# A change to a kernel

A Trainium2 kernel in Tile. Each change is traced through the code before it is run; then its result is given, and at the end why.

## The inputs

From the reference program:

~~~python
kernel_name = 'mk_gnn_ffn_d2_gnn_r16_6a7632'
~~~

The reference program's inputs, by name, type and shape:

~~~text
x: float32 [3125, 256]
src: int32 [50000]
dst: int32 [50000]
L0_gnn_W: float32 [256, 512]
L0_gnn_b: float32 [256]
L0_ffn_Wg: float32 [8, 256]
L0_ffn_bg: float32 [8]
L0_ffn_W1: float32 [8, 1024, 256]
L0_ffn_b1: float32 [8, 1024]
L0_ffn_W2: float32 [8, 256, 1024]
L0_ffn_b2: float32 [8, 256]
L1_gnn_W1: float32 [256, 256]
L1_gnn_W2: float32 [256, 256]
L1_gnn_b: float32 [256]
L1_ffn_router_w: float32 [8, 256]
L1_ffn_w1: float32 [8, 256, 256]
L1_ffn_b1: float32 [8, 256]
L1_ffn_w2: float32 [8, 256, 256]
L1_ffn_b2: float32 [8, 256]
~~~

## The kernel

This version passes the check below. Parts that the changes do not touch are left out, as marked.

~~~python
from contextlib import ExitStack
import concourse.bass as bass
import concourse.tile as tile
from concourse import mybir
from concourse.masks import make_identity
from concourse._compat import with_exitstack
F32 = mybir.dt.float32
F16 = mybir.dt.float16
BF16 = mybir.dt.bfloat16
I32 = mybir.dt.int32
AF = mybir.ActivationFunctionType
OP = mybir.AluOpType
AX = mybir.AxisListType
P = 128
D = 256
N = 3125
T = (N + P - 1) // P
LAST = N - (T - 1) * P
E = 50000
LA = 1
CD = (E + P - 1) // P
GE = 31
# ... lines 23 to 28 stand in the diff
KC = 416
NE = 8
H = 1024
# ... lines 32 to 38 stand in the diff
SHORT = (24, 16)
ROOM = [u * P - s for u, s in zip(UNITS, SHORT)]
SX = 2
XS = 12
def tokens(h):
    t0, t1 = HALVES[h]
    return min(t1 * P, N) - t0 * P
def extra(h):
    each = tokens(h) - ROOM[h]
    return max(min(-(-each // (SX * P)) * m, (2 * tokens(h) - m * (ROOM[h] - SX * P + 1)) // (SX * P))
               for m in range(1, NE + 1))
assert max(extra(h) for h in range(2)) <= XS
W = 4
GT = P // W
GW = (T * GT + P - 1) // P
SG = GT // 2
B = 32
NB = (E - P) // B + 2
BL = (E + B - 1) // B
def groups(n, size, first=0):
    return [(a, min(a + size, n)) for a in range(first, n, size)]
def run(steps):
    while True:
        try:
            next(steps)
        except StopIteration as end:
            return end.value
def pairs(ap, n):
    return ap[:, :, None, :].to_broadcast([P, ap.shape[1], n // 2, 2])
def in_pairs(ap):
    return ap.rearrange("p m (n i) -> p m n i", i=2)
def broadcast_rows(ap, n):
    return bass.AP(tensor=ap.tensor, offset=ap.offset, ap=[[0, P], [1, n]])
@with_exitstack
def gnn_ffn_kernel(ctx: ExitStack, tc: tile.TileContext, x, src_a, src_d, dst_d, dst_row,
                   gW, gb, fWg, fbg, fW1, fb1, fW2, fb2,
                   hW1, hW2, hb, rW, mw1, mb1, mw2, mb2, out):
    nc = tc.nc
    PSUM = bass.MemoryType.PSUM
    const = ctx.enter_context(tc.tile_pool(name="const", bufs=1))
    keep = ctx.enter_context(tc.tile_pool(name="keep", bufs=1))
    small = ctx.enter_context(tc.tile_pool(name="small", bufs=2))
    psum = ctx.enter_context(tc.tile_pool(name="psum", bufs=2, space=PSUM))
    dram = ctx.enter_context(tc.tile_pool(name="dram", bufs=1, space=bass.MemoryType.DRAM))
    def bank(shape, dtype, tag, bufs=2):
        return psum.tile(shape, dtype, tag=tag, name=tag, bufs=bufs)
    ENGINES = {mybir.EngineType.PE, mybir.EngineType.DVE, mybir.EngineType.Activation,
               mybir.EngineType.Pool, mybir.EngineType.SP}
    in_order = ExitStack()
    in_order.enter_context(tc.manual_schedule(engines=ENGINES))
    X = keep.tile([P, T, D], F32)
    si_all = keep.tile([P, CD], I32)
    nc.sync.dma_start(out=si_all, in_=src_d)
    for a, b in groups(T - 1, 6):
        nc.sync.dma_start(out=X[:, a:b, :], in_=x[a * P:b * P, :].rearrange("(t p) d -> p t d", p=P))
    di_all = keep.tile([P, CD], I32)
    nc.sync.dma_start(out=di_all, in_=dst_d)
    iota_i = const.tile([P, KC], I32)
    nc.gpsimd.iota(iota_i, pattern=[[1, KC]], base=0, channel_multiplier=0)
    ident = const.tile([P, P], F32)
    make_identity(nc, ident)
    lanei = const.tile([P, 1], I32)
    nc.gpsimd.iota(lanei, pattern=[[0, 1]], base=0, channel_multiplier=1 << 12)
    wexp = const.tile([P, GE], I32)
    nc.gpsimd.iota(wexp, pattern=[[8, GE]], base=3, channel_multiplier=0)
    nodei = const.tile([P, T], I32)
    nc.gpsimd.iota(nodei, pattern=[[P, T]], base=0, channel_multiplier=1)
    rowi = const.tile([P, 2], I32)
    nc.gpsimd.iota(rowi, pattern=[[1, 2]], base=0, channel_multiplier=2)
    upwardi = const.tile([P, NE], I32)
    nc.gpsimd.iota(upwardi, pattern=[[-1, NE]], base=NE, channel_multiplier=0)
    before_f = const.tile([P, NE, NE], F32)
    nc.gpsimd.memset(before_f, 1.0)
    nc.gpsimd.affine_select(out=before_f, in_=before_f, compare_op=OP.is_gt, fill=0.0, base=0,
                            pattern=[[1, NE], [-1, NE]], channel_multiplier=0)
    upper = const.tile([P, P], F32)
    nc.gpsimd.memset(upper, 1.0)
    nc.gpsimd.affine_select(out=upper, in_=upper, compare_op=OP.is_gt, fill=0.0, base=0,
                            pattern=[[1, P]], channel_multiplier=-1)
    eps = const.tile([P, 1], F32)
    nc.vector.memset(eps, EPS)
    zero_b = const.tile([P, 2 * D], BF16)
    nc.vector.memset(zero_b, 0.0)
    zeros = zero_b.bitcast(F32)
    nc.vector.memset(X[:, T - 1, :], 0.0)
    nc.sync.dma_start(out=X[:LAST, T - 1, :], in_=x[(T - 1) * P:, :])
    nf = (BL + P - 1) // P
    fi = keep.tile([P, nf], I32)
    nc.vector.memset(fi, 1 << 20)
    iota_f = const.tile([P, KC], F32)
    iota_h = const.tile([P, KC], F16)
    iota_b = const.tile([P, P], BF16)
    before = const.tile([P, NE, NE], BF16)
# ... lines 132 to 137 stand in the diff
    upward = const.tile([P, NE], F32)
    real = const.tile([P, 1], F32)
    node = const.tile([P, T], F32)
    def constants():
        nc.vector.tensor_copy(iota_f, iota_i)
        nc.vector.tensor_copy(iota_h, iota_i)
        nc.vector.tensor_copy(iota_b, iota_i[:, :P])
# ... lines 145 to 151 stand in the diff
        nc.vector.tensor_copy(upward, upwardi)
        nc.vector.tensor_scalar(real, row2[:, 0:1], float(2 * LAST), None, OP.is_lt)
        nc.vector.tensor_copy(node, nodei)
    of_first = ExitStack()
    fconst = of_first.enter_context(tc.tile_pool(name="fconst", bufs=1, side="right", reuse_waits="tile"))
    gWo = fconst.tile([P, KD, D + 2 * NE], F32)
    nc.scalar.dma_start(out=gWo[:, :, :D], in_=gW[:D, :].rearrange("(k p) o -> p k o", p=P))
    gWn = fconst.tile([P, KD, D + NE], F32)
    nc.scalar.dma_start(out=gWn[:, :, :D], in_=gW[D:, :].rearrange("(k p) o -> p k o", p=P))
    gbc = fconst.tile([P, KD], F32)
    nc.scalar.dma_start(out=gbc, in_=bass.AP(tensor=gb.tensor, offset=gb.offset, ap=[[1, P], [P, KD]]))
    gbt = fconst.tile([P, D], F32)
    nc.scalar.dma_start(out=gbt, in_=broadcast_rows(gb, D))
    fWgt = const.tile([P, KD, NE], F32)
    nc.scalar.dma_start(out=fWgt, in_=fWg.rearrange("(k p) e -> p k e", p=P))
    fbgt = const.tile([P, NE], F32)
    nc.scalar.dma_start(out=fbgt, in_=broadcast_rows(fbg, NE))
    nc.scalar.dma_start(out=fi[:, :nf - 1], in_=bass.AP(tensor=dst_row.tensor, offset=dst_row.offset,
                                                        ap=[[B, P], [B * P, nf - 1]]))
    nc.scalar.dma_start(out=fi[:BL - (nf - 1) * P, nf - 1:],
                        in_=bass.AP(tensor=dst_row.tensor, offset=dst_row.offset + (nf - 1) * B * P,
                                    ap=[[B, BL - (nf - 1) * P], [1, 1]]))
    hW1t = const.tile([P, KD, D], F32)
    nc.scalar.dma_start(out=hW1t, in_=hW1.rearrange("(k p) o -> p k o", p=P))
    hW2t = const.tile([P, KD, D], F32)
    nc.scalar.dma_start(out=hW2t, in_=hW2.rearrange("(k p) o -> p k o", p=P))
    hbt = const.tile([P, D], F32)
    nc.scalar.dma_start(out=hbt, in_=broadcast_rows(hb, D))
    rWt = const.tile([P, KD, NE], F32)
    nc.scalar.dma_start(out=rWt, in_=rW.rearrange("(k p) e -> p k e", p=P))
    wtab = dram.tile([NB, 2, P], I32, name="wtab")
    deg = keep.tile([P, T], F32)
    has = keep.tile([P, T], F32)
    nbr = keep.tile([P, T], I32)
    chunk = keep.tile([P, T], I32)
    def clear_steps(ytab):
        rows = ytab.shape[0]
        whole = rows // P
        cleared = ytab[:whole * P, :].rearrange("(p r) d -> p r d", p=P)
        for a, b in groups(whole, 8):
            nc.sync.dma_start(out=cleared[:, a:b, :], in_=zeros[:, None, :].to_broadcast([P, b - a, D]))
            yield
        if rows > whole * P:
            nc.sync.dma_start(out=ytab[whole * P:, :], in_=zeros[:rows - whole * P, :])
    def tables(h, layer, by_place=False, adds=False):
        rows = (FIXED[h] + XS * SX if by_place else HALVES[h][1] - HALVES[h][0]) * P
        return (dram.tile([rows, D], F32, name=f"xtab{layer}{h}{int(by_place)}"),
                dram.tile([2 * tokens(h), D], F32, name=f"ytab{layer}{h}") if not adds else None)
    tabs1 = [tables(h, 1) for h in range(2)]
    etab = dram.tile([CD, 2, P], F32, name="etab")
    ztab = dram.tile([T * P, D + NE], F32, name="ztab")
    mvx = fconst.tile([P, T, 2], F32)
    dev = fconst.tile([P, T], F32)
    gates = fconst.tile([P, 2, NE], F32)
# ... lines 206 to 211 stand in the diff
        nc.vector.bn_stats(st, src)
        nc.vector.bn_aggr(mv[:, t, :], st)
    def root(mv, t0, t1):
# ... lines 215 to 221 stand in the diff
        WT = pool.tile([P, 2, KD, KD, P], F32, name="WT", bufs=1)
        for w, W in enumerate((gWo, gWn)):
            pt = bank([P, KD, KD, P], F32, "tr")
            for k in range(KD):
                for o in range(KD):
                    nc.tensor.transpose(pt[:, k, o, :], W[:, k, o * P:(o + 1) * P], ident)
            nc.scalar.copy(WT[:, w], pt)
        nc.scalar.copy(gWo[:, :, D + NE:], fWgt)
        yield
        yield
        for w, W in enumerate((gWo, gWn)):
            pg = bank([P, KD, NE], F32, "y")
            for k in range(KD):
                for o in range(KD):
                    nc.tensor.matmul(pg[:, k, :], WT[:, w, k, o, :], fWgt[:, o, :], start=(o == 0),
                                     stop=(o == KD - 1))
            nc.scalar.copy(W[:, :, D:D + NE], pg)
            yield
        ps = bank([P, 2, NE], F32, "y")
        for k in range(KD):
            nc.tensor.matmul(ps[:, 0, :], ones_f, fWgt[:, k, :], start=(k == 0), stop=(k == KD - 1))
        for k in range(KD):
            nc.tensor.matmul(ps[:, 1, :], gbc[:, k:k + 1].to_broadcast([P, P]), fWgt[:, k, :], start=(k == 0),
                             stop=(k == KD - 1))
        nc.scalar.copy(gates, ps)
    turning, ready = {}, {}
    def turn_x(t):
        if t < T:
            pt = bank([P, KD, P], F32, "tr")
            for k in range(KD):
                nc.tensor.transpose(pt[:, k, :], ready[t][:, k * P:(k + 1) * P], ident)
            nc.scalar.copy(hT[:, t], pt)
    def times_w(pool, t):
        if 0 <= t < T:
            po = bank([P, D + NE], F32, "y")
            for k in range(KD):
                nc.tensor.matmul(po, hT[:, t, k, :], gWn[:, k, :], start=(k == 0), stop=(k == KD - 1))
            if t % 2 == 0:
                turning["z"] = pool.tile([P, 2, D + NE], F32, name="zs", bufs=4)
            nc.scalar.copy(turning["z"][:, t % 2, :], po)
            if t % 2 or t == T - 1:
                a = t - t % 2
                nc.sync.dma_start(out=ztab[a * P:(t + 1) * P, :].rearrange("(t p) d -> p t d", p=P),
                                  in_=turning["z"][:, :t + 1 - a, :])
    of_norm = ExitStack()
    xp = of_norm.enter_context(tc.tile_pool(name="front", bufs=1, side="right", reuse_waits="tile"))
    def norm_x(t):
        if t < T:
            ready[t] = xp.tile([P, D], F32, name="xn", bufs=15)
            normed_by_act(ready[t], X[:, t, :], mvx, t)
    def plus_bias(engine, t):
        engine.tensor_add(X[:, t, :], X[:, t, :], gbt)
    with tc.tile_pool(name="edges", bufs=2, reuse_waits="tile") as ep:
        WR = NB // 120
        assert WR * 120 == NB
        wrows = ep.tile([120, WR, 2, P], I32, bufs=1)
        for i, a in enumerate((src_a, dst_row)):
            def edges(first, dims):
                return bass.AP(tensor=a.tensor, offset=a.offset + first, ap=dims + [[1, P]])
            nc.sync.dma_start(out=wrows[:119, :, i, :], in_=edges(0, [[WR * B, 119], [B, WR]]))
            nc.sync.dma_start(out=wrows[119:, :WR - 1, i, :], in_=edges(119 * WR * B, [[1, 1], [B, WR - 1]]))
            nc.sync.dma_start(out=wrows[119:, WR - 1, i, :], in_=edges(E - P, [[1, 1]]))
        clears = [c for h in range(2) for c in (clear_steps(tabs1[h][1]),)]
        iota_2 = ep.tile([P, P], BF16, bufs=1)
        nc.vector.tensor_copy(iota_2, iota_i[:, :P])
        nc.vector.tensor_scalar(wexp, wexp, 23, None, OP.logical_shift_left)
        wb = ep.tile([P, GE, 2], BF16, bufs=1)
        nc.vector.tensor_copy(wb, wexp.bitcast(F32)[:, :, None].to_broadcast([P, GE, 2]))
        qi = ep.tile([P, NG * GE], I32, bufs=1)
        nc.vector.memset(qi[:, CD:], 0)
        ri = ep.tile([P, NG * GE], I32, bufs=1)
        nc.vector.memset(ri[:, CD:], -1)
        nc.vector.tensor_scalar(qi[:, :CD], si_all, P - 1, None, OP.bitwise_and)
        nc.vector.tensor_scalar(ri[:, :CD], si_all, 7, None, OP.arith_shift_right)
        qb = ep.tile([P, NG * GE, 2], BF16, bufs=1)
        nc.vector.tensor_copy(qb, qi[:, :, None].to_broadcast([P, NG * GE, 2]))
        rb = ep.tile([P, NG * GE, 2], BF16, bufs=1)
        nc.vector.tensor_copy(rb, ri[:, :, None].to_broadcast([P, NG * GE, 2]))
        sums = ep.tile([P, NG, 2, T], F32, bufs=1)
        hots = {}
        def one_hots(g):
            if g < NG:
                a, b = g * GE, (g + 1) * GE
                hot = ep.tile([P, GE, P], BF16, name="hot", bufs=3)
                nc.vector.tensor_tensor(in_pairs(hot), pairs(qb[:, a:b], P),
                                        in_pairs(iota_2[:, None, :].to_broadcast([P, GE, P])), OP.is_equal)
                tiles = ep.tile([P, GE, 2, TP], BF16, name="tiles", bufs=3)
                nc.vector.tensor_tensor(in_pairs(tiles[:, :, 0, :]), pairs(rb[:, a:b], TP),
                                        in_pairs(iota_2[:, None, :TP].to_broadcast([P, GE, TP])), OP.is_equal)
                nc.vector.tensor_tensor(in_pairs(tiles[:, :, 1, :]), in_pairs(tiles[:, :, 0, :]), pairs(wb, TP),
                                        OP.mult)
                hots[g] = hot, tiles
        sf = ep.tile([P, CD], F32, bufs=1)
        df = ep.tile([P, CD], F32, bufs=1)
        parts_e = groups(CD, P)
        def edge_rows(a, b):
            pe = bank([P, 2, P], F32, "y")
            nc.tensor.transpose(pe[:b - a, 0, :], sf[:, a:b], ident)
            nc.tensor.transpose(pe[:b - a, 1, :], df[:, a:b], ident)
# ... lines 321 to 370 stand in the diff
            if g >= lag:
                turn_x(g - lag)
                times_w(xp, g - lag - 1)
            if g % 2 == 0 and g:
                for t in (g - 2, g - 1):
                    norm_x(t)
                    plus_bias(nc.gpsimd, t)
            if g == NG - 2:
# ... lines 379 to 396 stand in the diff
        nc.vector.tensor_scalar(group, lasti, 8, None, OP.logical_shift_right)
        nc.vector.tensor_scalar(lasti, lasti, 255, None, OP.bitwise_and)
        nc.vector.tensor_scalar(lasti, lasti, -3.0, 0.0, OP.add, OP.max)
        nc.vector.tensor_scalar(lasti, lasti, 3, None, OP.logical_shift_right)
        nc.vector.scalar_tensor_tensor(chunk, group, float(GE), lasti, OP.mult, OP.add)
# ... lines 402 to 407 stand in the diff
                plus_bias(nc.gpsimd, t - 1)
            turn_x(t - NG + BESIDE)
            times_w(xp, t - NG + BESIDE - 1)
        for t in range(T + 1 - NG + BESIDE, T + 1):
            turn_x(t)
            times_w(xp, t - 1)
        nc.scalar.activation(deg, deg, AF.Sqrt)
        assert not any(next(c, 1) is None for c in clears)
    of_norm.close()
    def norm_stats(get, tiles_, tag, mv=None):
        n = len(tiles_)
        if mv is None:
            mv = small.tile([P, T, 2], F32, tag="mv" + tag, name="mv" + tag)
        for i, t in enumerate(tiles_):
            st = small.tile([P, 6], F32, tag="st", name="st", bufs=4)
            nc.vector.bn_stats(st, get(t))
            nc.vector.bn_aggr(mv[:, i, :], st)
        nc.scalar.activation(mv[:, :n, 1], mv[:, :n, 1], AF.Sqrt, bias=eps)
        nc.vector.reciprocal(mv[:, :n, 1], mv[:, :n, 1])
        return mv
    def normed(dst, src, mv, i):
        nc.vector.tensor_scalar(dst, src, mv[:, i, 0:1], mv[:, i, 1:2], OP.subtract, OP.mult)
    def last_edges(gp, t, bufs):
        er = gp.tile([P, 2, P], F32, name="er", bufs=bufs)
        nc.gpsimd.indirect_dma_start(
            out=er.rearrange("p i l -> p (i l)"), out_offset=None, in_=etab.rearrange("c i l -> c (i l)"),
            in_offset=bass.IndirectOffsetOnAxis(ap=chunk[:, t:t + 1], axis=0))
        return er
    def pick_edge(pick, i, er, t):
        nc.vector.scalar_tensor_tensor(pick[:, i, :], er[:, 0, :], node[:, t:t + 1], er[:, 1, :],
                                       OP.is_equal, OP.mult)
    def neighbours(gp, pick, t0, t1):
        pmax = gp.tile([P, 5], F32, name="pmax", bufs=2)
        nc.vector.tensor_reduce(pmax[:, :t1 - t0], pick[:, :t1 - t0], AX.X, OP.max)
        nc.vector.tensor_copy(nbr[:, t0:t1], pmax[:, :t1 - t0])
        nc.vector.tensor_scalar(nbr[:, t0:t1], nbr[:, t0:t1], (1 << 12) - 1, None, OP.bitwise_and)
    def near_z(gp, t, bufs):
        z = gp.tile([P, D + NE], F32, name="near", bufs=bufs)
        nc.gpsimd.indirect_dma_start(
            out=z, out_offset=None, in_=ztab,
            in_offset=bass.IndirectOffsetOnAxis(ap=nbr[:, t:t + 1], axis=0))
        return z
    def plus_own(t, by_act):
        po = bank([P, D + 2 * NE], F32, "big")
        own = po[:, :D]
        for k in range(KD):
            nc.tensor.matmul(po, hT[:, t, k, :], gWo[:, k, :], start=(k == 0), stop=(k == KD - 1 and not by_act))
        if by_act:
            nc.tensor.matmul(own, ident, X[:, t, :], start=False, stop=True)
            nc.scalar.copy(X[:, t, :], own)
            nc.scalar.copy(extra[:, t, :], po[:, D:])
        else:
            nc.vector.tensor_add(X[:, t, :], X[:, t, :], own)
            nc.vector.tensor_copy(extra[:, t, :], po[:, D:])
    def gate_of_own(gp, t0, t1):
        shape = [P, t1 - t0, NE]
        mine = pre[:, t0:t1]
        part = gp.tile([P, HALVES[0][1], NE], F32, name="part")[:, :t1 - t0]
        nc.vector.tensor_tensor(mine, extra[:, t0:t1, NE:], dev[:, t0:t1, None].to_broadcast(shape), OP.mult)
        nc.vector.tensor_tensor(part, mvx[:, t0:t1, 0:1].to_broadcast(shape),
                                gates[:, 0:1, :].to_broadcast(shape), OP.mult)
        nc.vector.tensor_add(mine, mine, part)
        nc.vector.tensor_add(mine, mine, extra[:, t0:t1, :NE])
        nc.vector.tensor_add(mine, mine, gates[:, 1:2, :].to_broadcast(shape))
    def plus_near(t, z):
        nc.vector.scalar_tensor_tensor(X[:, t, :], z[:, :D], has[:, t:t + 1], X[:, t, :], OP.mult, OP.add)
        nc.vector.scalar_tensor_tensor(pre[:, t, :], z[:, D:], has[:, t:t + 1], pre[:, t, :], OP.mult, OP.add)
    def gate_of_norm(gp, t0, t1):
        shape = [P, t1 - t0, NE]
        mine = pre[:, t0:t1]
        part = gp.tile([P, HALVES[0][1], NE], F32, name="part")[:, :t1 - t0]
        nc.vector.tensor_tensor(part, mv2[:, t0:t1, 0:1].to_broadcast(shape),
                                gates[:, 0:1, :].to_broadcast(shape), OP.mult)
        nc.vector.tensor_sub(mine, mine, part)
        nc.vector.tensor_tensor(mine, mine, mv2[:, t0:t1, 1:2].to_broadcast(shape), OP.mult)
        nc.vector.tensor_tensor(mine, mine, fbgt[:, None, :].to_broadcast(shape), OP.add)
    def store_rows(xtab, h, t0, t1, xn):
        first = HALVES[h][0]
        nc.sync.dma_start(out=xtab[(t0 - first) * P:(t1 - first) * P, :].rearrange("(t p) d -> p t d", p=P),
                          in_=xn[:, :t1 - t0, :])
    def rank_steps(rp, rank, score, a, b):
# ... lines 489 to 493 left out
        nc.vector.tensor_tensor(beat, other, mine, OP.is_gt)
# ... lines 495 to 500 left out
        nc.vector.tensor_reduce(rank[:, a:b], beat, AX.X, OP.add)
# ... lines 502 to 514 left out
    class Scores:
# ... lines 516 to 521 left out
        def exps(self):
            high = self.rp.tile([P, self.n], F32, name="high")
            nc.vector.tensor_reduce(high, self.score, AX.X, OP.max)
# ... lines 525 to 533 left out
    def route_steps(r, rp, h, pl, layer, sc=None):
        t0, t1 = HALVES[h]
        n = t1 - t0
        stride, room = float(UNITS[h] * P), float(ROOM[h])
# ... lines 538 to 541 left out
        if softmax_first:
# ... lines 543 to 545 left out
            nc.vector.tensor_reduce(total, sc.ex, AX.X, OP.add)
# ... lines 547 to 551 left out
        if r.by_expert:
# ... lines 553 to 555 left out
            nc.vector.tensor_reduce(lowest, back, AX.X, OP.max)
# ... lines 557 to 576 left out
        nc.vector.tensor_tensor_scan(flat, ones_f[:, 0:1].to_broadcast([P, NE * n]), count, 0.0,
# ... lines 578 to 586 left out
        nc.vector.tensor_scalar(shift, iota_f[:, :NE], stride, None, OP.mult)
# ... lines 588 to 599 left out
        r.last = keep.tile([P, NE], F32, tag=f"last{layer}{h}", name="last")
        nc.vector.tensor_tensor_scan(r.last, ones_f[:, :NE], extras, 0.0, OP.mult, OP.add)
        r.over = r.last[0:1, NE - 1:]
        yield
        away = rp.tile([P, NE], F32, name="away")
        nc.vector.tensor_sub(away, r.last, extras)
        nc.vector.tensor_scalar(away, away, float(SX * P), FIXED[h] * P - 0.5, OP.mult, OP.add)
# ... lines 607 to 615 left out
        nc.vector.tensor_tensor(past, place, stop[:, :, None].to_broadcast([P, NE, n]), OP.is_gt)
# ... lines 617 to 623 left out
        for i in range(2):
# ... lines 625 to 627 left out
            nc.vector.tensor_reduce(r.at[:, i, :], got, AX.X, OP.add)
        yield
        r.weight = keep.tile([P, 2, n], F32, tag=f"weight{layer}{h}", name="weight")
        if t1 == T:
            none = rp.tile([P, 1], F32, name="none")
            nc.vector.tensor_scalar(none, real, -float(1 << 15), float(1 << 15), OP.mult, OP.add)
# ... lines 634 to 643 left out
        nc.vector.tensor_reduce(total, comb, AX.X, OP.add)
# ... lines 645 to 648 left out
        for i in range(2):
            got = rp.tile([P, n, NE], F32, name="got")
            nc.vector.tensor_mul(got, one[i], comb)
            nc.vector.tensor_reduce(r.weight[:, i, :], got, AX.X, OP.add)
# ... lines 653 to 655 left out
        elif layer == 1:
            r.weight_x = keep.tile([P, 2, n], F32, tag=f"weightx{h}", name="weight_x")
            nc.vector.scalar_tensor_tensor(r.weight_x, r.at, FIXED[h] * P - 0.5, r.weight, OP.is_gt, OP.mult)
        yield
    def list_steps(r, rp, h, layer, c0, c1):
        t0, t1 = HALVES[h]
# ... lines 662 to 671 left out
        nc.vector.tensor_scalar(cb, qi[:, :, :, None].to_broadcast([P, 2, n, 2]), -float(c0), None, OP.add)
# ... lines 673 to 684 left out
        parts = [(i, a, b) for i in range(2) for a, b in groups(n, r.part)]
# ... lines 686 to 689 left out
        for i, a, b in parts:
# ... lines 691 to 715 left out
        nc.vector.tensor_scalar(low, pt[:, 1, :], -float(2 * P), None, OP.add)
        which = rp.tile([P, nl], F32, name="which")
        nc.vector.scalar_tensor_tensor(which, pt[:, 0, :], float(2 * P), low, OP.mult, OP.add)
# ... lines 719 to 723 left out
        if not r.adds:
            none = rp.tile([P, nl], F32, name="no")
            nc.vector.tensor_scalar(none, pt[:, 0, :], 0.5, float(1 << 20), OP.is_lt, OP.mult)
            nc.vector.tensor_tensor(put, which, none, OP.max)
            r.lists[c0, c1] = (take, put)
        else:
            step = rp.tile([P, nl], F32, name="step")
            spare = spares[h][:, c0:c1]
            nc.vector.scalar_tensor_tensor(step, take, float(t0 * P), spare, OP.add, OP.subtract)
            nc.vector.scalar_tensor_tensor(step, pt[:, 0, :], 0.5, step, OP.is_gt, OP.mult)
            nc.vector.tensor_tensor(put, step, spare, OP.add)
            mine = keep.tile([P, nl], F32, tag=f"mine{h}{c0}", name="mine")
            nc.vector.tensor_reduce(mine, pt[:, 2:, :].rearrange("p k c -> p c k"), AX.X, OP.add)
            r.lists[c0, c1] = (take, put, mine)
        r.done = True
    def extra_sets(rp, h, r, layer):
        past = rp.tile([1, XS, NE], F32, name="xpast")
        nc.vector.tensor_tensor(past, iota_f[0:1, :XS, None].to_broadcast([1, XS, NE]),
                                r.last[0:1, None, :].to_broadcast([1, XS, NE]), OP.is_ge)
        who = rp.tile([1, XS], F32, name="who")
        nc.vector.tensor_reduce(who, past, AX.X, OP.add)
        r.expert = keep.tile([1, XS], I32, tag=f"expert{layer}{h}", name="expert")
        nc.vector.tensor_scalar(r.expert, who, float(NE - 1), None, OP.min)
        for _ in list_steps(r, rp, h, layer, FIXED[h], FIXED[h] + XS * SX):
            pass
    def score_steps(sp, h, t0, t1, pl, Wt, xtab, also=None, kept=None, queue=nc.sync):
        first = HALVES[h][0]
        mv = norm_stats(lambda t: X[:, t, :], list(range(t0, t1)), "x")
        yield
        xn = kept if kept is not None else sp.tile([P, 5 if t1 - t0 > 1 else 1, D], F32, name="xn5" if t1 - t0 > 1 else "xn1")
        for t in range(t0, t1):
            normed(xn[:, t - t0, :], X[:, t, :], mv, t - t0)
# ... lines 756 to 800 left out
    def experts(fp, sets, routed, tabs, weights, nh, act, beside=(), fresh=False, loaded=None, now=None,
# ... lines 802 to 818 left out
        def expert(k):
            h, e, x = sets[k]
            if x is None:
                return slice(e, e + 1)
            if (h, x) not in who:
# ... lines 824 to 828 left out
                who.update({(h, i): v for i, v in zip(mine, regs)})
# ... lines 830 to 854 left out
        def turn(k):
            if k < len(sets):
                n = units(k)[1]
                many, last = rows(k)
                while len(taken.get(k, ())) < n:
# ... lines 860 to 862 left out
                for i in range(KD):
                    px = bank([P, max(UNITS) * P], F32, "tr")
                    for j in range(n):
                        m = last if j == n - 1 else P
# ... lines 867 to 870 left out
        with tc.manual_schedule(engines=ENGINES):
# ... lines 872 to 881 left out
            for k, (h, e, x) in enumerate(sets):
# ... lines 883 to 889 left out
                for c in range(nh):
# ... lines 891 to 896 left out
                    nc.scalar.activation(hid[:, c, :many], ph[:, :many], act, bias=bt[:, 0, c:c + 1])
# ... lines 898 to 902 left out
                for j in range(n):
# ... lines 904 to 921 left out
                    else:
                        nc.scalar.activation(y[:m], y[:m], AF.Identity, scale=to[2][:m])
# ... lines 924 to 935 left out
    def results(fp, h, ytab, t0, t1, bufs=2):
# ... lines 937 to 954 left out
        for t0, t1 in groups(HALVES[h][1], 2, HALVES[h][0]):
# ... lines 956 to 970 left out
    def windows():
        with tc.tile_pool(name="windows", bufs=1, reuse_waits="tile") as wp:
# ... lines 973 to 981 left out
            for j in range(nf + 1):
                if j < nf:
                    less[j] = wp.tile([P, GW * P], BF16, name="less", bufs=3)
                    nc.vector.tensor_scalar(less[j], first, ff[:, j:j + 1], None, OP.is_gt)
# ... lines 986 to 996 left out
            nc.vector.tensor_scalar(begin_i, begin, float(NB - 1), None, OP.min)
# ... lines 998 to 1033 left out
            nc.vector.scalar_tensor_tensor(lowf, low, -float(W), of, OP.add, OP.mult)
            for r in range(W):
                same = wp.tile([P, GW, P], F32)
                nc.vector.tensor_scalar(same, lowf, float(r - W), None, OP.is_equal)
                yield
                nc.vector.tensor_reduce(into[:, :, r], same, AX.X, OP.add)
# ... lines 1040 to 1048 left out
    def total_in(sp, into):
# ... lines 1050 to 1054 left out
        nc.vector.tensor_scalar(some_in, degin, 0.5, None, OP.is_gt)
        all_in = sp.tile([P, 1], F32, name="all_in")
        nc.vector.tensor_reduce(all_in, degin, AX.X, OP.add)
# ... lines 1058 to 1060 left out
        nc.tensor.matmul(pa, all_in, ones_f[:, 0:1], start=True, stop=True)
        yield
        nc.vector.tensor_scalar(missed, pa, -1.0, float(E), OP.mult, OP.add)
        yield
    def count_edges(hp, t0, t1):
# ... lines 1066 to 1068 left out
        def make(i):
            if i < 2 * t1:
                mine = slice(i * n, (i + 1) * n)
# ... lines 1072 to 1101 left out
    assert FIXED[1] * P <= placed.shape[0]
# ... lines 1103 to 1105 left out
    with tc.tile_pool(name="ffn", bufs=2, reuse_waits="tile") as fp:
# ... lines 1107 to 1112 left out
        with tc.tile_pool(name="gnn", bufs=2, reuse_waits="tile") as gp:
# ... lines 1114 to 1120 left out
            def near(t0, t1):
                for t in range(t0, t1):
                    plus_near(t, near_z(gp, t, 8))
                    stat(X[:, t, :], mv2, t)
            def finish(t0, t1):
                scales(mv2, t0, t1)
# ... lines 1127 to 1147 left out
            root(mv2, 0, 5)
# ... lines 1149 to 1156 left out
            root(mv2, 5, 10)
# ... lines 1158 to 1162 left out
            root(mv2, 10, n)
# ... lines 1164 to 1168 left out
            for k in range(2):
                for part in range(2):
                    load_weights(fp, weights1, HC, slice(k, k + 1), loaded1[k], part)
# ... lines 1172 to 1181 left out
            assert not others
        def first_layer_rest():
            with tc.tile_pool(name="gnn_b", bufs=2, reuse_waits="tile") as gp:
# ... lines 1185 to 1211 left out
                for t0, t1 in spans:
                    for t in range(t0, t1):
                        plus_near(t, z[t])
                        stat(X[:, t, :], mv2, t)
# ... lines 1216 to 1219 left out
                    root(mv2, t0, t1)
# ... lines 1221 to 1230 left out
        def beside_first():
            yield from first_layer_rest()
            of_edges.close()
            with tc.tile_pool(name="route", bufs=1, reuse_waits="tile") as rp:
# ... lines 1235 to 1238 left out
            with tc.tile_pool(name="onehots", bufs=2, reuse_waits="tile") as hp:
# ... lines 1240 to 1258 left out
        kp = ctx.enter_context(tc.tile_pool(name="parts", bufs=1, side="right", reuse_waits="tile"))
        cp = ctx.enter_context(tc.tile_pool(name="comb1", bufs=2, side="right", reuse_waits="tile"))
        stats = kp.tile([P, T, 2], F32)
        parts = kp.tile([P, T, 3, D], BF16)
        def combine_and_split(h):
            spans = groups(HALVES[h][1], 2, HALVES[h][0])
            ahead = []
            for g, (t0, t1) in enumerate(spans):
# ... lines 1267 to 1274 left out
                mv = stats[:, t0:t1, :]
                for i in range(t1 - t0):
                    st = small.tile([P, 6], F32, tag="st", name="st", bufs=4)
                    nc.vector.bn_stats(st, X[:, t0 + i, :])
                    nc.vector.bn_aggr(mv[:, i, :], st)
                nc.scalar.activation(mv[:, :, 1], mv[:, :, 1], AF.Sqrt, bias=eps)
                yield
                yield
                scale = small.tile([P, 5], F32, name="scale")
                nc.vector.reciprocal(mv[:, :, 1], mv[:, :, 1])
                nc.vector.tensor_mul(scale[:, :t1 - t0], mv[:, :, 1], deg[:, t0:t1])
                lines = []
                for t in range(t0, t1):
                    line = cp.tile([P, D], F32, name="line")
                    nc.vector.tensor_scalar(line, X[:, t, :], mv[:, t - t0, 0:1], scale[:, t - t0:t - t0 + 1],
                                            OP.subtract, OP.mult)
                    nc.scalar.copy(parts[:, t, 0, :], line)
# ... lines 1292 to 1295 left out
                for t in range(t0, t1):
                    rest = cp.tile([P, D], F32, name="rest")
                    nc.vector.tensor_sub(rest, lines[t - t0], parts[:, t, 0, :])
                    nc.scalar.copy(parts[:, t, 1, :], rest)
# ... lines 1300 to 1302 left out
                for t in range(t0, t1):
                    nc.gpsimd.tensor_sub(parts[:, t, 2, :], rests[t - t0], parts[:, t, 1, :])
# ... lines 1305 to 1314 left out
    def dense_steps(gp, t, s, feat, some, emb, sq):
# ... lines 1316 to 1334 left out
        junk = gp.tile([P, D], F32, name="junk", bufs=1)
        yield
        nc.scalar.activation(junk, emb, AF.Square, accum_out=sq)
# ... lines 1338 to 1361 left out
    def to_the_end():
# ... lines 1363 to 1366 left out
        gp = finishing.enter_context(tc.tile_pool(name="prod", bufs=1, reuse_waits="tile"))
        sp = finishing.enter_context(tc.tile_pool(name="score2", bufs=1, reuse_waits="tile"))
        with tc.tile_pool(name="ahead2", bufs=2, reuse_waits="tile") as ap2:
# ... lines 1370 to 1383 left out
            def finish_steps(t, s):
# ... lines 1385 to 1404 left out
                if h == 0 and t1 == HALVES[0][1]:
                    with tc.tile_pool(name="route2", bufs=1, reuse_waits="tile") as rp:
# ... lines 1407 to 1409 left out
            def place_steps(rp, t0, t1, xn):
                a, n = t0 - HALVES[1][0], t1 - t0
                stride, room = float(UNITS[1] * P), float(ROOM[1])
                if a == 0:
                    state["scores"] = Scores(keep, 1)
                    state["next"] = gp.tile([P, NE], F32, name="next")
                    nc.vector.tensor_scalar(state["next"], iota_f[:, :NE], stride, None, OP.mult)
# ... lines 1417 to 1442 left out
                nc.vector.tensor_scalar(stop, iota_f[:, :NE], stride, room - 0.5, OP.mult, OP.add)
                past = rp.tile([P, NE, n], F32, name="past")
                nc.vector.tensor_tensor(past, place, stop[:, :, None].to_broadcast([P, NE, n]), OP.is_gt)
                nc.vector.scalar_tensor_tensor(place, past, float(1 << 15), place, OP.mult, OP.add)
                yield
                to = rp.tile([P, 2, n], F32, name="to")
                for i in range(2):
                    got = rp.tile([P, n, NE], F32, name="got")
                    nc.vector.tensor_mul(got, one[i], place.rearrange("p e t -> p t e"))
                    nc.vector.tensor_reduce(to[:, i, :], got, AX.X, OP.add)
                if t1 == T:
                    none = rp.tile([P, 1], F32, name="none")
                    nc.vector.tensor_scalar(none, real, -float(1 << 15), float(1 << 15), OP.mult, OP.add)
# ... lines 1456 to 1476 left out
            for n, batch in enumerate([pairs[:4]] + [[p] for p in pairs[4:]]):
                sums = {}
                for i, (a, b) in enumerate(batch):
# ... lines 1480 to 1483 left out
                    sums[a] = bank([P, 2, D], F32, tag, 2 if tag == "big" else 1)
                    nc.tensor.matmul(sums[a].rearrange("p t d -> p (t d)"), all_b, zero_b,
# ... lines 1486 to 1490 left out
                for (i0, i1), some in turns:
                    for i in range(i0, i1):
                        for a, b in some:
                            for t in range(a, b):
                                for k in range(3):
                                    nc.tensor.matmul(sums[a][:, t - a, :], at[t][:, i, :],
                                                     parts[:, i, k, :], start=False,
                                                     stop=(i == T - 1 and k == 2 and t == b - 1))
                for a, b in batch:
                    for t in range(a, b):
                        if t == T - 1:
                            last = sums[a][:, 0, :]
                            continue
                        run(finish_steps(t, sums[a][:, t - a, :]))
                        if due and t < T - 2:
                            with tc.tile_pool(name="place", bufs=1, reuse_waits="tile") as rp:
# ... lines 1507 to 1512 left out
        def beside_third():
            yield from finish_steps(T - 1, last)
            with tc.tile_pool(name="place", bufs=1, reuse_waits="tile") as rp:
# ... lines 1516 to 1518 left out
            with tc.tile_pool(name="route3", bufs=1, reuse_waits="tile") as rp:
# ... lines 1520 to 1533 left out
        def beside_fourth():
            while now2[0] <= NE:
                yield
            pools.append(lasts.enter_context(tc.tile_pool(name="last", bufs=1, reuse_waits="tile")))
            with tc.tile_pool(name="behind", bufs=1, reuse_waits="tile") as zp:
# ... lines 1539 to 1558 left out
                assert not spans and not ahead
# ... lines 1560 to 1567 left out
        with tc.manual_schedule(engines=ENGINES):
            for i in range(2):
                if i:
                    y1s = [one_result(pools[0], t0, t1, 1) for t0, t1 in last_spans]
                for (t0, t1), (y1, _) in zip(last_spans, y1s):
# ... lines 1573 to 1585 left out
        with fits.Else():
            with tc.tile_pool(name="ffn2", bufs=3, reuse_waits="tile") as fp:
                spare_rows(fp)
                routed2[1].by_place = False
                for h in range(2):
                    routed2[h].adds = True
                    with tc.tile_pool(name="route4", bufs=1, reuse_waits="tile") as rp:
                        extra_sets(rp, h, routed2[h], 2)
                    experts(fp, extras_of(h), routed2, tabs2, weights2, KD, AF.Gelu)
    def to_the_end_by_edges():
        with tc.tile_pool(name="ffn", bufs=2, reuse_waits="tile") as fp:
            combine_all(cp, 1, routed1[1], tabs1[1][1], False)
            for h in range(2):
                with tc.tile_pool(name="route4", bufs=1, reuse_waits="tile") as rp:
# ... lines 1600 to 1602 left out
        with tc.tile_pool(name="sorted", bufs=1) as op:
            idx = op.tile([P, KC], I32)
            local = op.tile([P, KC], F32)
            dtile = op.tile([1, KC], I32)
            with tc.tile_pool(name="sort", bufs=1) as sp:
                def work(tag, dtype, n=CD):
                    return sp.tile([P, KC], dtype, tag=tag, name=tag)[:, :n]
                def sort_steps():
                    di = di_all
                    si = si_all
# ... lines 1613 to 1635 left out
                    nc.vector.tensor_scalar(full, run[:, CD - 1:CD], float(P - 1), None, OP.add)
# ... lines 1637 to 1647 left out
                    past = work("f4", F32, KC)[:T]
                    nc.vector.tensor_scalar(past, iota_f[:T, :], end, None, OP.is_ge)
                    ptile = bank([1, KC], F32, "tr")
                    nc.tensor.matmul(ptile, ones_f[:T, 0:1], past, start=True, stop=True)
                    nc.vector.tensor_scalar(dtile, ptile, float(T - 1), None, OP.min)
                    start = sp.tile([T, 1], F32)
                    nc.vector.tensor_scalar(start, first, float(P), 1.0, OP.mult, OP.add)
# ... lines 1655 to 1658 left out
                    for i, (a, b) in enumerate(groups(CD, GC)):
# ... lines 1660 to 1665 left out
                        nc.tensor.matmul(pr[:, :n], ones_f[:T, :], spread[:, :n], start=False, stop=True)
                        mine = sp.tile([P, GC, T], F32, bufs=2)
                        nc.vector.tensor_tensor(mine[:, :n], pr[:, :n], hot[:, a:b], OP.mult)
                        nc.vector.tensor_reduce(place[:, a:b], mine[:, :n], AX.X, OP.add)
# ... lines 1670 to 1688 left out
                    p1 = bank([P, KC], F32, "sa", 1)
                    p2 = bank([P, KC], F32, "sb", 1)
                    for c in range(CD):
# ... lines 1692 to 1697 left out
                        kh = sp.tile([P, KC], F16, bufs=3)
# ... lines 1699 to 1701 left out
                    got2 = work("i0", I32, KC)
                    nc.vector.tensor_copy(got2, p2)
                    low = work("i1", I32, KC)
# ... lines 1705 to 1709 left out
            with tc.tile_pool(name="gnn2", bufs=1) as gp:
                feat = gp.tile([P, T, D], F32)
                table = dram.tile([N, D + 1], F32)
                for t0, t1 in groups(T, 5):
                    mv = norm_stats(lambda t: X[:, t, :], list(range(t0, t1)), "x")
                    for t in range(t0, t1):
                        normed(feat[:, t, :], X[:, t, :], mv, t - t0)
# ... lines 1717 to 1724 left out
                for k0, k1 in groups(NK, GK):
# ... lines 1726 to 1728 left out
                    for k in range(k0, k1):
# ... lines 1730 to 1734 left out
                        nc.vector.tensor_scalar(to, iota_f[:, :P], local[:, k:k + 1], None, OP.is_equal)
# ... lines 1736 to 1739 left out
                for t0, t1 in groups(T, 5):
# ... lines 1741 to 1743 left out
                    nc.vector.tensor_scalar(some[:, :t1 - t0], acc[:, t0:t1, D:], 0.5, None, OP.is_gt)
# ... lines 1745 to 1750 left out
        with tc.tile_pool(name="spares", bufs=1, reuse_waits="tile") as pool:
            spare_rows(pool)
            routed2 = []
            for h, (a, b) in enumerate(HALVES):
                with tc.tile_pool(name="score2", bufs=2, reuse_waits="tile") as sp, tc.tile_pool(name="route2", bufs=1, reuse_waits="tile") as rp:
# ... lines 1756 to 1761 left out
            with tc.tile_pool(name="ffn2", bufs=3, reuse_waits="tile") as fp:
# ... lines 1763 to 1813 left out
~~~

## The check

Each version is built for the chip and then run in the instruction-level simulator with its race detector on. The run must end, and the outputs must be finite and agree with the reference within bounds. A version can fail by a data race, a semaphore race, a deadlock, NaN or inf, wrong values, a read of memory that it has not written, or a refusal by the build. The simulator fills memory that was never written with NaN and refuses most reads of bytes that still belong to an earlier tile. Tile gives a tile its slot at its first write; tiles of one tag take their slots in the order in which the code first writes them, while other ready work may be reordered; a deadlock over slots is found when the kernel is built.

## Change 1, to the kernel above

~~~diff
--- before.py
+++ after.py
@@ -23,6 +23,10 @@
 TP = T + T % 2
 NG = (CD + GE - 1) // GE
 BESIDE = 10
+SUMMED = {0: (13,), 1: (14, 4), 2: (15, 6), 3: (16, 8), 4: (17, 10), 5: (18, 12), 6: (19,), 7: (20,), 8: (21,),
+          9: (22, 23), 10: (24,)}
+ROOTED = {8: (12, 19), 11: (19, T)}
+BY_ACT = {t for ts in SUMMED.values() for t in ts}
 OWN_AT = (2, 3, 4, 6, 7)
 GC = 20
 NK = (E + T * (P - 1)) // P
@@ -32,7 +36,8 @@
 HC = H // P
 KD = D // P
 EPS = 1e-5
-assert NK <= KC
+ROOT = float(D) ** 0.5
+assert NK <= KC and ROOT == 16.0
 HALVES = ((0, 14), (14, T))
 UNITS = (4, 3)
 FIXED = [NE * u for u in UNITS]
@@ -132,6 +137,7 @@
     upper_b = const.tile([P, P], BF16)
     tile1 = const.tile([P, T, 2], BF16)
     ones_f = const.tile([P, P], F32)
+    nc.gpsimd.memset(ones_f, 1.0)
     ones_b = const.tile([P, 1], BF16)
     all_b = const.tile([P, P], BF16)
     row2 = const.tile([P, 2], F32)
@@ -145,7 +151,6 @@
         nc.vector.tensor_copy(before, before_f)
         nc.vector.tensor_copy(upper_b, upper)
         nc.vector.tensor_copy(tile1, iota_i[:, 1:T + 1, None].to_broadcast([P, T, 2]))
-        nc.vector.memset(ones_f, 1.0)
         nc.vector.memset(ones_b, 1.0)
         nc.vector.memset(all_b, 1.0)
         nc.vector.tensor_copy(row2, rowi)
@@ -206,6 +211,7 @@
     extra = fconst.tile([P, T, 2 * NE], F32)
     pre = fconst.tile([P, T, NE], F32)
     minus = fconst.tile([P, T], F32)
+    sumx = fconst.tile([P, T], F32)
     hT = fconst.tile([P, T, KD, P], F32)
     def stat(src, mv, t):
         st = small.tile([P, 6], F32, tag="st", name="st", bufs=4)
@@ -215,7 +221,10 @@
         nc.scalar.activation(dev[:, t0:t1] if mv is mvx else mv[:, t0:t1, 1], mv[:, t0:t1, 1], AF.Sqrt, bias=eps)
     def scales(mv, t0, t1):
         nc.vector.reciprocal(mv[:, t0:t1, 1], dev[:, t0:t1] if mv is mvx else mv[:, t0:t1, 1])
-        nc.vector.scalar_tensor_tensor(minus[:, t0:t1], mv[:, t0:t1, 0], -1.0, mv[:, t0:t1, 1], OP.mult, OP.mult)
+        parts = [t0] + [t for t in range(t0 + 1, t1) if (t in BY_ACT) != (t - 1 in BY_ACT)] + [t1]
+        for a, b in zip(parts, parts[1:]):
+            mean, by = (sumx[:, a:b], ROOT) if a in BY_ACT else (mv[:, a:b, 0], -1.0)
+            nc.vector.scalar_tensor_tensor(minus[:, a:b], mean, by, mv[:, a:b, 1], OP.mult, OP.mult)
     def normed_by_act(dst, src, mv, t):
         nc.scalar.activation(dst, src, AF.Identity, bias=minus[:, t:t + 1], scale=mv[:, t, 1:2])
     def gate_products(pool):
@@ -321,50 +330,59 @@
             et = ep.tile([P, 2, P], F32, name="et", bufs=4)
             nc.scalar.copy(et[:b - a], pe[:b - a])
             nc.sync.dma_start(out=etab[a:b], in_=et[:b - a])
-        sumx = ep.tile([P, T, 3], F32, bufs=1)
         def sum_x(t):
-            if NG <= t < T:
-                junk = ep.tile([P, D], F32, name="junk", bufs=2)
-                nc.scalar.activation(junk, X[:, t, :], AF.Identity, accum_out=sumx[:, t, 0:1])
-                nc.gpsimd.tensor_scalar(sumx[:, t, 1:2], sumx[:, t, 0:1], -1.0 / D, None, OP.mult)
-                nc.gpsimd.tensor_scalar(mvx[:, t, 0:1], sumx[:, t, 0:1], 1.0 / D, None, OP.mult)
+            junk = ep.tile([P, D], F32, name="junk", bufs=2)
+            nc.scalar.activation(junk, X[:, t, :], AF.Identity, scale=-1.0 / (D * ROOT), accum_out=sumx[:, t:t + 1])
         def square_x(t):
-            if NG <= t < T:
-                junk = ep.tile([P, D], F32, name="junk", bufs=2)
-                nc.scalar.activation(junk, X[:, t, :], AF.Square, bias=sumx[:, t, 1:2], accum_out=sumx[:, t, 2:3])
-                nc.gpsimd.tensor_scalar(mvx[:, t, 1:2], sumx[:, t, 2:3], 1.0 / D, None, OP.mult)
+            junk = ep.tile([P, D], F32, name="junk", bufs=2)
+            nc.scalar.activation(junk, X[:, t, :], AF.Square, bias=sumx[:, t:t + 1], scale=1.0 / ROOT,
+                                 accum_out=mvx[:, t, 1:2])
+        gbase = ep.tile([P, NG], F32, bufs=1)
+        last = ep.tile([P, 2, T], F32, bufs=1)
+        def last_key(i, a, b):
+            expo = ep.tile([P, NG, T], I32, name="expo", bufs=1)[:, :b - a]
+            nc.vector.tensor_scalar(expo, sums[:, a:b, 1, :].bitcast(I32), 23, None, OP.logical_shift_right)
+            key = ep.tile([P, NG, T], F32, name="key", bufs=1)[:, :b - a]
+            nc.vector.scalar_tensor_tensor(key, expo, 0.5, gbase[:, a:b, None].to_broadcast([P, b - a, T]),
+                                           OP.is_gt, OP.mult)
+            nc.vector.tensor_add(key, key, expo)
+            nc.vector.tensor_reduce(last[:, i], key.rearrange("p g t -> p t g"), AX.X, OP.max)
         one_hots(0)
-        constants()
         one_hots(1)
-        half = (NG + T) // 2
         lag = NG - BESIDE
         more = gate_products(ep)
         next(more)
         for g in range(NG):
             one_hots(g + 2)
-            stat(X[:, g, :], mvx, g)
+            if g not in BY_ACT:
+                stat(X[:, g, :], mvx, g)
             if g % 2 == 0 and g:
                 scales(mvx, g - 2, g)
+            if g - 1 in ROOTED:
+                scales(mvx, *ROOTED[g - 1])
+            if g == NG - 2:
+                nc.vector.tensor_scalar(gbase, iota_i[:, :NG], 256.0, None, OP.mult)
             if g == NG - 1:
-                scales(mvx, NG, half)
-            if g == 1:
+                last_key(0, 0, NG - 2)
+            if g == 0:
                 lanef = ep.tile([P, 1], F32, bufs=1)
-                nc.vector.tensor_copy(lanef, lanei)
-                nc.vector.tensor_copy(sf, si_all)
-                nc.vector.tensor_scalar(df, di_all, lanef, None, OP.add)
+                nc.gpsimd.tensor_copy(lanef, lanei)
+                nc.gpsimd.tensor_copy(sf, si_all)
+                nc.gpsimd.tensor_scalar(df, di_all, lanef, None, OP.add)
             hot, tiles = hots.pop(g)
             n = min(GE, CD - g * GE)
             pg = bank([P, 2, T], F32, "sb" if g % 2 else "sa", 1)
             for j in range(n):
                 nc.tensor.matmul(pg, hot[:, j, :], tiles[:, j, :, :T], start=(j == 0), stop=(j == n - 1))
-            root(mvx, g, g + 1)
-            if g == NG - 2:
-                root(mvx, NG, half)
+            if g < NG - 1:
+                root(mvx, g, g + 1)
             nc.scalar.copy(sums[:, g], pg)
-            sum_x(NG + g)
-            square_x(NG + g - 1)
-            if g == NG - 1:
-                root(mvx, half, T)
+            for t in SUMMED.get(g, ()):
+                sum_x(t)
+            for t in SUMMED.get(g - 1, ()):
+                square_x(t)
+            if g in ROOTED:
+                root(mvx, *ROOTED[g])
             if 2 <= g < 2 + len(parts_e):
                 edge_rows(*parts_e[g - 2])
             next(more, None)
@@ -379,18 +397,9 @@
                 nc.sync.dma_start(out=wtab.rearrange("(p r) i l -> p r i l", p=120), in_=wrows)
             if g > 1 and clears and next(clears[0], 0) == 0:
                 clears.pop(0)
-        scales(mvx, NG - 1, NG)
-        scales(mvx, half, T)
-        expo = ep.tile([P, NG, T], I32, bufs=1)
-        nc.vector.tensor_scalar(expo, sums[:, :, 1, :].bitcast(I32), 23, None, OP.logical_shift_right)
-        gbase = ep.tile([P, NG], F32, bufs=1)
-        nc.vector.tensor_scalar(gbase, iota_f[:, :NG], 256.0, None, OP.mult)
-        key = ep.tile([P, NG, T], F32, bufs=1)
-        nc.vector.scalar_tensor_tensor(key, expo, 0.5, gbase[:, :, None].to_broadcast([P, NG, T]),
-                                       OP.is_gt, OP.mult)
-        nc.vector.tensor_add(key, key, expo)
-        last = ep.tile([P, T], F32, bufs=1)
-        nc.vector.tensor_reduce(last, key.rearrange("p g t -> p t g"), AX.X, OP.max)
+        last_key(1, NG - 2, NG)
+        nc.vector.tensor_tensor(last[:, 0], last[:, 0], last[:, 1], OP.max)
+        last = last[:, 0]
         lasti = ep.tile([P, T], I32, bufs=1)
         nc.vector.tensor_copy(lasti, last)
         group = ep.tile([P, T], I32, bufs=1)
@@ -402,6 +411,7 @@
         nc.vector.tensor_scalar(has, last, 0.5, None, OP.is_gt)
         nc.vector.tensor_reduce(deg, sums[:, :, 0, :].rearrange("p g t -> p t g"), AX.X, OP.add)
         nc.vector.tensor_scalar(deg, deg, 1.0, None, OP.max)
+        constants()
         for t in range(NG, T + 1):
             norm_x(t - 1)
             if t <= HALVES[0][1]:
~~~

### Trace

1. Hunks in the diff's order.
- Constants: `SUMMED`, `ROOTED`, `BY_ACT`, then `ROOT` with its assert.
- `ones_f`: the memset goes from DVE, inside `constants()`, to gpsimd at once.
- `sumx` moves from `ep`, shape [P, T, 3], to `fconst`, shape [P, T].
- `scales` splits its range by `BY_ACT` and takes the mean from `sumx` or from `mv[..., 0]`.
- `sum_x` and `square_x` lose their gpsimd follow-ups. `gbase`, `last` and `last_key` (tags `expo`, `key`, bufs 1) are new.
- The loop has new `stat`, `scales` and `root` placement, and `lanef`, `sf`, `df` on gpsimd.
- After the loop, `last_key(1, NG - 2, NG)` and a max replace the single key block, and `constants()` comes after `deg`.

2. Numbers. T = 25 and CD = 391. NG = ceil(391/31) = 13, D = 256, and ROOT = 16, so the assert holds. `BY_ACT` = {4, 6, 8, 10, 12} and 13 to 24. The remaining tiles 0, 1, 2, 3, 5, 7, 9, 11 get `stat`, and each has g < 13. Every tile 0 to 24 has exactly one source of statistics.

3. Is the ACT arithmetic right? `sum_x` accumulates x·(-1/(256·16)), so `sumx` = -mean/16. `square_x` squares x/16 + `sumx` = (x - mean)/16 and accumulates to sum((x - mean)²)/256, the variance, into `mvx[:, t, 1:2]`. `minus` = `sumx`·16·rstd = -mean·rstd. The ScalarE page gives func(scale·in + bias) with an accumulator output, so this form is supported. The values agree with the bn path.

4. Does each `root` come after its squares? All of these are on ACT in code order.
- First trips: g = 0 sums 13. g = 1 sums 14 and 4 and squares 13. g = 2 squares 14 and 4.
- Tile 4 is squared at g = 2 and rooted at g = 4. Tile 6 is squared at 3 and rooted at 6, tile 8 at 4 and 8, tile 10 at 5 and 10.
- Middle: `root(mvx, 12, 19)` at g = 8. Tiles 12 and 18 were squared at g = 6.
- Last: at g = 11 `square_x(24)` stands before `root(mvx, 19, 25)`, and 22 and 23 were squared at g = 10.
Variances are complete before they are rooted.

5. Does `scales` come after `root`, and before `norm_x`? At g = 6, `scales(mvx, 4, 6)` splits into [4, 5) by `sumx` and [5, 6) by the mean in `mvx`, whose `stat` was at g = 5. At g = 9 `scales(mvx, 12, 19)` follows the root of g = 8. At g = 12 `scales(10, 12)` and `scales(19, 25)` follow the roots of g = 10 and 11. The first `norm_x` after the loop is tile 12, already scaled. Coverage of 0 to 24 is complete, and `dev` is covered likewise.

6. Can the fixed engine order deadlock? DVE at g = 9 waits for ACT's root of g = 8, which stands behind `nc.scalar.copy(sums[:, g], pg)` for g = 8. That copy needs PE's products of `hots[8]`, which DVE issued at g = 6. `one_hots(11)` takes the slot of hot 8 (three buffers), freed by those same products. No wait points back to a later DVE instruction. At g = 12 `last_key(0, 0, 11)` needs copies up to g = 10, all independent of what DVE does later. The order is acyclic.

7. Does `plus_bias` change X before ACT sums it? It changes tile 4 at g = 6, after its sum and square at g = 1 and 2. Tile 12 is summed at g = 5 and squared at g = 6, and its bias comes after the loop. The statistics see the original X.

8. `last_key`. The first call gives `last[:, 0]` over groups 0 to 10 and the second gives `last[:, 1]` over 11 and 12. `gbase` is written at g = 11 from `iota_i`, before both. The slots of `expo` and `key` are reused by DVE itself. `last = last[:, 0]` rebinds only after both calls. The maximum over the two parts is the maximum over all groups.

9. What reads a constant before the late `constants()`? In the edges block `gate_products` uses `ones_f`, now written by gpsimd at the start. `gbase` now reads `iota_i`, and the one-hots use `iota_2`. `ident` and `eps` never came from `constants()`. The printed lines of the block before the new call name none of the others. `lanef`, `sf` and `df` on gpsimd have SBUF operands only, and `edge_rows` first reads them at g = 2. The largest value, 127·4096 + 3124, is below 2^24. Nothing printed is read too early here.

10. A removed write: the old `sum_x` held `nc.gpsimd.tensor_scalar(mvx[:, t, 0:1], sumx[:, t, 0:1], 1.0 / D, None, OP.mult)`. Who still needs `mvx[:, t, 0]`? `scales` no longer does for `BY_ACT` tiles. `gate_of_own` does: `nc.vector.tensor_tensor(part, mvx[:, t0:t1, 0:1].to_broadcast(shape), gates[:, 0:1, :].to_broadcast(shape), OP.mult)`. The diff has no hunk there.

11. Does anything else write that column? `bn_aggr(mv[:, t, :], st)` in `stat` writes both columns, but `if g not in BY_ACT` now skips 4, 6, 8, 10 and 12, and 13 to 24 never had it. `square_x` writes only `1:2`, `root` writes `dev`, and `scales` writes column 1. `mvx = fconst.tile([P, T, 2], F32)` has no memset. Seventeen of 25 means have no writer in printed code.

12. Is `gate_of_own` reached? Its call sites are in omitted lines. `plus_near` reads `pre[:, t, :]`, and the only printed initial write of `pre` is `mine = pre[:, t0:t1]` in `gate_of_own`. `near` calls `plus_near` for its tiles, and the first tile without a mean is already t = 4. The read is then of bytes in a pool opened near the start, never written under this name. The simulator holds NaN there, and if the read were let through, that NaN would go through `part` into `pre` and the gate scores.

13. Weighing. Ordering, arithmetic, slots and operand rules hold in the printed lines. The fault is the lost mean of the `BY_ACT` tiles, read by DVE in `gate_of_own` on every schedule. It is first met as a read of never-written SBUF. The forecast is a failure as an unwritten read, with NaN as the nearest alternative label.

Verdict before the run: it reads memory that it has not written, or goes out of bounds (chance of passing: 4 in 100).

### Result

The version read memory that it had not written, or went out of bounds.

~~~text
RuntimeError: Attempt to read data for sbuf tensor mvx_161 (id: 48) accessed memory that's partially uninitialized
~~~

## Trying a fix

Steps 10 and 11 found it: `mvx_161` is `mvx`, partially uninitialized because `BY_ACT` tiles lack column 0. Only `scales` still handles their means, so it supplies the column. The same slip in `scales(mv2, t0, t1)` takes layer-one `sumx`; the choice must require `mv is mvx`.

~~~diff
--- before.py
+++ after.py
@@ -222,7 +222,10 @@
     def scales(mv, t0, t1):
         nc.vector.reciprocal(mv[:, t0:t1, 1], dev[:, t0:t1] if mv is mvx else mv[:, t0:t1, 1])
-        parts = [t0] + [t for t in range(t0 + 1, t1) if (t in BY_ACT) != (t - 1 in BY_ACT)] + [t1]
+        by_act = BY_ACT if mv is mvx else set()
+        parts = [t0] + [t for t in range(t0 + 1, t1) if (t in by_act) != (t - 1 in by_act)] + [t1]
         for a, b in zip(parts, parts[1:]):
-            mean, by = (sumx[:, a:b], ROOT) if a in BY_ACT else (mv[:, a:b, 0], -1.0)
+            if a in by_act:
+                nc.vector.tensor_scalar(mv[:, a:b, 0], sumx[:, a:b], -ROOT, None, OP.mult)
+            mean, by = (sumx[:, a:b], ROOT) if a in by_act else (mv[:, a:b, 0], -1.0)
             nc.vector.scalar_tensor_tensor(minus[:, a:b], mean, by, mv[:, a:b, 1], OP.mult, OP.mult)
     def normed_by_act(dst, src, mv, t):
~~~

Every tile passes through `scales` once for `mvx` by the end of the loop, so all 17 missing means are written as `sumx` times -16 before `gate_of_own` reads them. For `mv2` the old formula returns. No tile is added, and the new DVE instructions read what DVE already waits for there. The remaining risk is a left-out line that reads a constant before the late `constants()`. Chance of passing: 85 in 100.

The patched version passed the check.

The run confirms that the patched version passes in the simulator; it was not run on a chip. The patch cures the fault, at the price of six small DVE writes in `scales`; `gate_of_own` could instead form the mean from `sumx`. "Only `scales` still handles their means" is false: `sum_x` makes them, scaled. The forecast's order before `gate_of_own` rests on left-out calls. The `mv2` hunk, never tested alone, is not proven; no printed line reads `minus` after that call.

## Why change 1 failed

Never-written memory may not be read by a DVE instruction such as the one in `gate_of_own`. That rule comes from the check, and the message reports its breach without naming the instruction; `gate_of_own` is the only printed reader of the missing means.

Before the change, `bn_aggr` in `stat` wrote both columns for tiles 0 to 12, and the gpsimd follow-up of `sum_x` wrote column 0 for the rest.

A chip would be harmed by the code's own arithmetic: whatever bytes lay in those means would enter `pre` and the gate scores. Not run.

The trace in hindsight. The forecast before change 1 was right. Steps 10 to 12 decided it, and they hold; the count of seventeen missing means does too.

Step 12 rested on left-out call sites of `gate_of_own`. The result settles that an unwritten part of `mvx` is read. The passing patch adds, in `mvx`, only writes of column 0 of the `BY_ACT` tiles, so that column was what was missing; neither run names the instruction. Step 9 covered only printed lines for early readers of `constants()`. The patched version keeps the late call and passes, so in the simulator that doubt closes, as do the order and deadlock questions of steps 4 to 6.

The trace did not ask what `scales(mv2, t0, t1)` does with `BY_ACT`. As changed, it would fill `minus` from `sumx` there for the `BY_ACT` tiles. Step 1 calls `gbase` and `last` new, which is false: both stood after the loop before the change, and of the three only `last_key` is new.

To carry over. When a statistic moves to another engine or to a scaled buffer, list every reader of each column of the old buffer, including those in later functions the diff does not touch, and find a writer for every tile index.
